# A change to a kernel

A Trainium2 kernel in Tile. Each change is traced through the code before it is run; then its result is given, and at the end why.

## The inputs

The reference program's inputs, by name, type and shape:

~~~text
x: float32 [4, 128, 64, 64]
L0_conv_pe: float32 [4096, 128]
L0_conv_norm_g: float32 [128]
L0_conv_norm_b: float32 [128]
L0_conv_conv1_w: float32 [128, 1, 3, 3]
L0_conv_conv1_b: float32 [128]
L0_conv_ca1_w: float32 [32, 128]
L0_conv_ca2_w: float32 [128, 32]
L0_conv_conv2_w: float32 [128, 1, 3, 3]
L0_conv_conv2_b: float32 [128]
L0_conv_head_w: float32 [1, 128]
L0_conv_head_b: float32 [1]
L0_conv_in_proj_w: float32 [512, 128]
L0_conv_conv1d_w: float32 [256, 4]
L0_conv_conv1d_b: float32 [256]
L0_conv_x_proj_w: float32 [40, 256]
L0_conv_dt_proj_w: float32 [256, 8]
L0_conv_dt_proj_b: float32 [256]
L0_conv_A_log: float32 [256, 16]
L0_conv_D: float32 [256]
L0_conv_out_proj_w: float32 [128, 256]
L1_conv_weight: float32 [128, 128, 3, 3]
L1_conv_bias: float32 [128]
L2_attn_rx_theta: float32 [8]
L2_attn_ry_theta: float32 [8]
L2_attn_w_comb: float32 [128, 128]
L2_attn_b_comb: float32 [128]
L2_attn_w1: float32 [512, 8]
L2_attn_b1: float32 [512]
L2_attn_w2: float32 [128, 512]
L2_attn_b2: float32 [128]
L2_attn_g1: float32 [128]
L2_attn_beta1: float32 [128]
L2_attn_g2: float32 [128]
L2_attn_beta2: float32 [128]
L2_ffn_gate_w: float32 [64, 128]
L2_ffn_gate_b: float32 [64]
L2_ffn_weight1: float32 [64, 129, 512]
L2_ffn_weight2: float32 [64, 513, 128]
L3_attn_Wq: float32 [128, 128]
L3_attn_bq: float32 [128]
L3_attn_Wk: float32 [128, 128]
L3_attn_bk: float32 [128]
L3_attn_Wv: float32 [128, 128]
L3_attn_bv: float32 [128]
L3_attn_Wo: float32 [128, 128]
L3_attn_bo: float32 [128]
L3_ffn_gate_w: float32 [64, 128]
L3_ffn_gate_b: float32 [64]
L3_ffn_weight1: float32 [64, 129, 512]
L3_ffn_weight2: float32 [64, 513, 128]
~~~

## The kernel

This version passes the check below. Parts that the changes do not touch are left out, as marked.

~~~python
import math
from contextlib import ExitStack
import concourse.bass as bass
import concourse.tile as tile
from concourse import mybir
from concourse.masks import make_identity
from concourse._compat import with_exitstack
F32 = mybir.dt.float32
F32R = mybir.dt.float32r
I32 = mybir.dt.int32
AF = mybir.ActivationFunctionType
ALU = mybir.AluOpType
AX = mybir.AxisListType
PSUM = bass.MemoryType.PSUM
P = 128
NB = 4
HW = 64
L = HW * HW
CH = 512
NCH = L // CH
NTT = L // P
# ... lines 22 to 24 left out
class Common:
    def __init__(self, tc, pool):
# ... lines 27 to 39 left out
        nc.vector.tensor_tensor(self.center, self.ident, self.mean, ALU.subtract)
# ... lines 41 to 46 left out
        self.col = pool.tile([P, 256], F32, name="col")
        nc.vector.tensor_copy(self.col, self.col_i)
        self.row = pool.tile([P, 2], F32, name="row")
        nc.vector.tensor_copy(self.row[:, 0:1], self.row_i)
        nc.vector.tensor_scalar(self.row[:, 1:2], self.row[:, 0:1], 128.0, None, ALU.add)
# ... lines 52 to 62 left out
    def same_block(self, name, shift):
# ... lines 64 to 67 left out
        nc.vector.tensor_scalar(t, c, r, None, ALU.is_equal)
        return t
    def mm(self, out, lhsT, rhs, start=True, stop=True):
        self.nc.tensor.matmul(out, lhsT, rhs, start=start, stop=stop)
    def layernorm(self, out, src, work, psum, g=None, b=None):
        nc = self.nc
        for _ in self.layernorm_steps(out, src, work, psum, g, b):
            pass
    def layernorm_steps(self, out, src, work, psum, g=None, b=None):
        nc = self.nc
        xc = psum.tile([P, CH], F32, name="ln_xc", tag="mm")
        self.mm(xc, self.center, src)
        sq = work.tile([P, CH], F32, name="ln_sq")
        nc.scalar.activation(sq, xc, AF.Square)
# ... lines 82 to 87 left out
        nc.scalar.activation(sd, vt[:, :, 0:1], AF.Sqrt, bias=self.eps5)
        nc.vector.reciprocal(sd, sd)
        rs = work.tile([P, CH // 32, 32], F32, name="ln_rs")
        nc.vector.transpose(rs, sd.to_broadcast([P, CH // 32, 32]))
        rs = rs.rearrange("p a b -> p (a b)")
        if g is None:
            nc.vector.tensor_tensor(out, xc, rs, ALU.mult)
        else:
            nc.vector.scalar_tensor_tensor(rs, xc, g, rs, ALU.mult, ALU.mult)
            nc.gpsimd.tensor_scalar(out, rs, b, None, ALU.add)
    def groupnorm_padded(self, xb, xp, small, psum):
        nc = self.nc
        st = small.tile([P, NCH, 6], F32, name="gn_st")
        for c in range(NCH):
# ... lines 102 to 104 left out
        mv = small.tile([P, 2], F32, name="gn_mv")
# ... lines 106 to 109 left out
        gm = small.tile([P, 1], F32, name="gn_gm")
        nc.vector.tensor_copy(gm, mp)
        d = small.tile([P, 1], F32, name="gn_d")
        nc.vector.tensor_tensor(d, mv[:, 0:1], gm, ALU.subtract)
        v2 = small.tile([P, 1], F32, name="gn_v2")
# ... lines 115 to 118 left out
        sd = small.tile([P, 1], F32, name="gn_sd")
        nc.scalar.activation(sd, vp, AF.Sqrt, bias=self.eps5)
        rs = small.tile([P, 1], F32, name="gn_rs")
        nc.vector.reciprocal(rs, sd)
        nc.gpsimd.memset(xp[:, 0, :], 0.0)
        nc.gpsimd.memset(xp[:, HW + 1, :], 0.0)
        nc.gpsimd.memset(xp[:, 1 : HW + 1, 0:1], 0.0)
        nc.gpsimd.memset(xp[:, 1 : HW + 1, HW + 1 : HW + 2], 0.0)
        off = small.tile([P, 1], F32, name="gn_off")
        nc.vector.scalar_tensor_tensor(off, gm, -1.0, rs, ALU.mult, ALU.mult)
        yield
        for c in range(NCH):
            nc.scalar.activation(
                xp[:, 1 + 8 * c : 9 + 8 * c, 1 : HW + 1],
                xb[:, c * CH : (c + 1) * CH].rearrange("p (y x) -> p y x", x=HW),
                AF.Identity,
                bias=off,
                scale=rs,
# ... lines 137 to 139 left out
    def conv3x3(self, ps, taps, xp, c):
        for k in range(9):
            ky, kx = divmod(k, 3)
            self.mm(
                ps.rearrange("p (y x) -> p y x", x=HW),
                taps[:, k, :],
                xp[:, 8 * c + ky : 8 * c + ky + 8, kx : kx + HW],
# ... lines 147 to 149 left out
    def cos(self, out, src, work, shape, name):
# ... lines 151 to 153 left out
        nc.vector.tensor_scalar(k, k, ROUND, None, ALU.subtract)
# ... lines 155 to 158 left out
        nc.scalar.activation(out, r, AF.Sin, bias=self.half_pi[: shape[0]], scale=-1.0)
# ... lines 160 to 163 left out
def matrix(nc, pool, m, name, k=1):
    rows, f = m.shape
    if k == 1:
        t = pool.tile([rows, f], F32, name=name)
        nc.sync.dma_start(out=t, in_=m)
    else:
        t = pool.tile([rows // k, k, f], F32, name=name)
        nc.sync.dma_start(out=t, in_=m.rearrange("(k p) f -> p k f", k=k))
    return t
def rows(nc, pool, v, name):
# ... lines 174 to 184 stand in the diff
        big = pool("l0_big", 1)
        small = pool("l0_small", 1)
        norm_g = column(nc, cst, w["norm_g"], "norm_g")
        norm_b = column(nc, cst, w["norm_b"], "norm_b")
        conv1_b = column(nc, cst, w["conv1_b"], "conv1_b")
        conv2_b = column(nc, cst, w["conv2_b"], "conv2_b")
        ca1_wT = matrix(nc, cst, w["ca1_wT"], "ca1_wT")
        ca2_wT = matrix(nc, cst, w["ca2_wT"], "ca2_wT")
# ... lines 193 to 199 stand in the diff
        a_neg = cst.tile([P, NQ, NG], F32, name="a_neg")
        for z in range(2):
            for q in range(NQ):
                nc.sync.dma_start(
                    out=a_neg[64 * z : 64 * z + 64, q, :].unsqueeze(2),
                    in_=w["A_log"][64 * q : 64 * q + 64, :].rearrange("d (g z) -> d g z", z=2)[:, :, z : z + 1],
                )
        d_skip = column(nc, cst, w["D"], "d_skip", 2)
        out_projT = matrix(nc, cst, w["out_proj_wT"], "out_projT", 2)
# ... lines 209 to 232 stand in the diff
        head_bc = cst.tile([P, P], F32, name="head_bc")
        nc.vector.tensor_scalar(head_bc, K.ones, head_w, None, ALU.mult)
        mask = cst.tile([96, 32], F32, name="mask")
        nc.vector.tensor_scalar(mask, K.col[0:96, 0:32], row32[0:96], None, ALU.is_equal)
        def depthwise(v, name):
# ... lines 238 to 244 left out
            nc.vector.tensor_tensor(
                m,
                mask.unsqueeze(1).to_broadcast([96, 12, 32]),
                t.rearrange("p g x -> p (g x)").unsqueeze(2).to_broadcast([96, 12, 32]),
                ALU.mult,
            )
# ... lines 251 to 261 stand in the diff
            return t
        def in_order(b, made, work, psum):
            xp = big.tile([P, HW + 2, HW + 2], F32, name="xp", tag=f"seq{b % 2}")
            yield from K.groupnorm_padded(image(b), xp, small, psum)
            fp = big.tile([P, HW + 2, HW + 2], F32, name="fp", tag="mid")
            nc.gpsimd.memset(fp[:, 0, :], 0.0)
            nc.gpsimd.memset(fp[:, HW + 1, :], 0.0)
            nc.gpsimd.memset(fp[:, 1 : HW + 1, 0:1], 0.0)
# ... lines 270 to 276 stand in the diff
                            out=t[32 * ky : 32 * ky + 32, g],
                            in_=img[32 * g : 32 * g + 32, 8 * c + ky : 8 * c + ky + 8, :].rearrange("p y x -> p (y x)"),
                        )
                return t
            def convolved(under, taps):
                ps = psum.tile([P, CH], F32, name="conv", tag="mm")
                for kx in range(3):
                    for g in range(4):
                        mm(
                            ps[32 * g : 32 * g + 32].rearrange("p (y x) -> p y x", x=HW),
                            taps[:, 3 * g + kx, :],
                            under[:, g].rearrange("p (y x) -> p y x", x=HW + 2)[:, :, kx : kx + HW],
                            start=kx == 0,
                            stop=kx == 2,
                        )
# ... lines 292 to 299 stand in the diff
                    AF.Gelu,
# ... lines 301 to 313 stand in the diff
            c1 = small.tile([32, 1], F32, name="c1")
            nc.scalar.activation(c1, c1p, AF.Relu)
            yield
            c2p = psum.tile([P, 1], F32, name="c2p", tag="mm")
            mm(c2p, ca2_wT, c1)
            ca = small.tile([P, 1], F32, name="ca")
            nc.scalar.activation(ca, c2p, AF.Sigmoid)
            sm = small.tile([P, 256], F32, name="sm")
            for c in range(NCH):
                inside = xp[:, 1 + 8 * c : 9 + 8 * c, 1 : HW + 1]
                rect = lambda t: t.rearrange("p (y x) -> p y x", x=HW)
                mp = psum.tile([P, CH], F32, name="pv_mean", tag="mm")
                mm(rect(mp), K.center, inside)
# ... lines 327 to 349 stand in the diff
                    AX.XY,
                    ALU.add,
                )
                yield
            beats = []
            for h in range(2):
                dg = small.tile([P, P], F32, name="dg")
# ... lines 357 to 364 stand in the diff
                yield
            rp = psum.tile([P, 256], F32, name="rank_ps", tag="mm")
            for h in range(2):
                mm(rp, K.ones, beats[h], start=h == 0, stop=h == 1)
            rank = small.tile([P, 256], F32, name="rank")
            nc.vector.tensor_copy(rank, rp)
            perm, perm_inv = [], []
            for h in range(2):
                dg = small.tile([P, P], F32, name="dg")
# ... lines 374 to 380 stand in the diff
                nc.vector.tensor_scalar(pi, rank, K.row[:, h : h + 1], None, ALU.is_equal)
                perm_inv.append(pi)
                yield
            xn = big.tile([P, 16, 256], F32, name="xn", tag="mid")
            for c in range(NCH):
                cols = slice(c * CH, (c + 1) * CH)
                pe = work.tile([P, CH], F32, name="pe", tag="sc")
                nc.sync.dma_start(out=pe, in_=w["peT"][:, cols])
                x1 = work.tile([P, CH], F32, name="x1", tag="pv")
                nc.gpsimd.tensor_tensor(
                    x1.rearrange("p (y x) -> p y x", x=HW),
                    pe.rearrange("p (y x) -> p y x", x=HW),
                    xp[:, 1 + 8 * c : 9 + 8 * c, 1 : HW + 1],
# ... lines 394 to 398 left out
                for a in range(2):
                    nc.scalar.activation(
                        xn[:, :, 16 * (2 * c + a) : 16 * (2 * c + a) + 16].rearrange("p (y x) b -> p y b x", x=4),
                        xl[:, a * 256 : (a + 1) * 256].rearrange("p (y b x) -> p y b x", y=4, x=4),
                        AF.Identity,
                        bias=norm_b,
                        scale=norm_g,
# ... lines 406 to 410 left out
            for o in range(0, 16, 2):
# ... lines 412 to 415 left out
                ts = work.tile([P, 4, P], F32, name="perm_s", tag="pv")
# ... lines 417 to 419 left out
                for j in range(4):
                    mm(pp[:, j // 2, :], ts[:, j, :], perm[j % 2], start=j % 2 == 0, stop=j % 2 == 1)
                nc.scalar.copy(by_rank[:, o : o + 2, :], pp)
                yield
            made.append((xq, perm_inv))
        def scan(seqs, others, work, psum, psbc, psex, psy):
            chunks = [(b, c) for b in range(NB) for c in range(NCH)]
            entered, gates, carries, ys = {}, {}, {}, {}
            def gate(n, d):
                b, c = chunks[n]
                if d == 0:
# ... lines 431 to 437 stand in the diff
                    for d in range(2):
                        gate(n - 1, d)
                    return
                b, c = chunks[n]
                xq, t0 = seqs[b][0], c * CH
                xc = work.tile([P, 2, CH], F32, name="xc")
                for d in range(2):
                    ps = psum.tile([P, CH], F32, name="xc_ps", tag="mm")
                    for k in range(4):
                        mm(
                            ps,
                            taps1d[:, k, d * P : (d + 1) * P],
                            xq[:, t0 + k : t0 + k + CH],
                            start=k == 0,
                            stop=k == 3,
                        )
                    nc.scalar.activation(xc[:, d, :], ps, AF.Silu, bias=conv1d_b[:, d : d + 1])
# ... lines 455 to 486 stand in the diff
                nc.gpsimd.tensor_tensor(dt, dt, e, ALU.add)
                yield
                nc.gpsimd.tensor_tensor(dtx, dt, xc, ALU.mult)
                twice = []
                for name, src in (("dt2", dt), ("dtx2", dtx)):
                    t = work.tile([P, NQ, CH], F32, name=name)
                    for z in range(2):
                        for a in range(2):
                            nc.sync.dma_start(
                                out=t[64 * z : 64 * z + 64].rearrange("p (h a) f -> p a h f", a=2)[:, a],
# ... lines 497 to 503 stand in the diff
                for d in range(2):
                    nc.vector.scalar_tensor_tensor(
                        xc[:, d, :], xc[:, d, :], d_skip[:, d : d + 1], yp[:, d, :], ALU.mult, ALU.add
                    )
                nc.gpsimd.tensor_tensor(xc, xc, sz, ALU.mult)
                yield
                op = psum.tile([P, CH], F32, name="out_ps", tag="mm")
# ... lines 511 to 521 stand in the diff
                for q in range(NQ):
                    h, a = divmod(q, 2)
# ... lines 524 to 537 stand in the diff
                    nc.vector.tensor_tensor(hs, dtx2, bb.unsqueeze(1).to_broadcast([P, NQ, CH]), ALU.mult)
                    for q in range(NQ):
                        ex = psex.tile([P, CH], F32, name="decay")
                        nc.scalar.activation(ex, dt2[:, q, :], AF.Exp, scale=a_neg[:, q, g : g + 1])
# ... lines 542 to 550 stand in the diff
                        nc.gpsimd.tensor_tensor(at, at, cs.unsqueeze(1).to_broadcast([P, 2, CH]), ALU.mult)
                    due = BESIDE * (NG * c + g) // (NG * NCH - NG - 1) if c > 0 or g > 1 else 0
                    if done < due:
                        next(beside, None)
# ... lines 555 to 563 stand in the diff
                        done += 1
                    if past is not None:
                        add(*past)
                        if g == 0:
                            leaving = leave(past[0])
                            next(leaving)
                    past = n, g, hs
            add(*past)
            for _ in leave(past[0]):
                pass
        def put_back(xb, om, perm_inv, prep, psum):
            by_rank = om.rearrange("p (r o) -> p o r", o=16)
            by_patch = xb.rearrange("p (a y b x) -> p y x a b", a=16, y=4, b=16, x=4)
            for o in range(0, 16, 2):
# ... lines 578 to 581 left out
                ts = prep.tile([P, 4, P], F32, name="perm_s", tag="pv")
                nc.scalar.copy(ts, tp)
# ... lines 584 to 587 left out
                for j in range(2):
                    y, x = divmod(o + j, 4)
                    at = by_patch[:, y, x]
                    nc.vector.tensor_tensor(
                        at, at, pp[:, j, :].rearrange("p (a b) -> p a b", b=16), ALU.add
                    )
                yield
        def convolve(b, xb, psum):
            xp = big.tile([P, HW + 2, HW + 2], F32, name="xp", tag=f"seq{b % 2}")
            yield from K.groupnorm_padded(xb, xp, small, psum)
            for c in range(NCH):
                ps = psum.tile([P, CH], F32, name="conv", tag="mm")
                K.conv3x3(ps, taps, xp, c)
                at = xb[:, c * CH : (c + 1) * CH]
                nc.vector.scalar_tensor_tensor(at, ps, bias, at, ALU.add, ALU.add)
                yield
            nc.sync.dma_start(out=xd[b], in_=xb)
# ... lines 605 to 609 left out
        seqs = []
        with (
            tc.tile_pool(name="l0_first", bufs=2) as work,
            tc.tile_pool(name="l0_ps", bufs=8, space=PSUM) as psum,
        ):
            for _ in in_order(0, seqs, work, psum):
                pass
        with (
            tc.tile_pool(name="l0_prep", bufs=1) as prep,
            tc.tile_pool(name="l0_scan", bufs=2) as work,
            tc.tile_pool(name="l0_ps", bufs=3, space=PSUM) as psum,
            tc.tile_pool(name="l0_psbc", bufs=1, space=PSUM) as psbc,
            tc.tile_pool(name="l0_psex", bufs=2, space=PSUM) as psex,
            tc.tile_pool(name="l0_psy", bufs=1, space=PSUM) as psy,
            tc.manual_schedule(engines={mybir.EngineType.PE}),
        ):
            def others(b):
                if b > 0:
                    yield from end(b - 1, seqs[b - 1], prep, psum)
                if b + 1 < NB:
                    yield from in_order(b + 1, seqs, prep, psum)
            scan(seqs, others, work, psum, psbc, psex, psy)
        with (
            tc.tile_pool(name="l0_last", bufs=2) as work,
            tc.tile_pool(name="l0_ps", bufs=8, space=PSUM) as psum,
        ):
            for _ in end(NB - 1, seqs[NB - 1], work, psum):
                pass
def layer2_attention(K, xd, dpool, w):
    nc, tc, mm = K.nc, K.tc, K.mm
    NH, HD = 16, 8
    NJ = 4
    BT = NTT // NJ
    scale = 1.0 / math.sqrt(HD)
    with ExitStack() as ctx:
        pool = lambda name, bufs, **kw: ctx.enter_context(tc.tile_pool(name=name, bufs=bufs, **kw))
        cst = pool("l2_const", 1)
# ... lines 647 to 655 left out
        w1T = matrix(nc, cst, w["w1T"], "w1T")
        w2T = matrix(nc, cst, w["w2T"], "w2T", 4)
# ... lines 658 to 660 left out
        w_comb = matrix(nc, cst, w["w_combT"], "w_comb")
        place = cst.tile([P, 4, 32], F32, name="place")
        nc.vector.memset(place, 0.0)
        row32 = K.shifted("row32", K.row_i, 1, (31, None, ALU.bitwise_and))
        for a in range(4):
            nc.vector.tensor_scalar(
                place[:, a, 0:HD], K.col[:, HD * a : HD * a + HD], row32, None, ALU.is_equal
# ... lines 668 to 670 left out
        nc.vector.tensor_scalar(
            quarter, K.col[:, 0:4].unsqueeze(2).to_broadcast([P, 4, HD]), row4, None, ALU.is_equal
        )
        head_d = dpool.tile([2, P, L], F32, name="head_d")
        value_d = dpool.tile([NH, 32, NJ - 1, 4, BT, HD], F32, name="value_d")
        num_d = dpool.tile([2, P, L], F32, name="num_d")
        den_d = dpool.tile([2, NH, L], F32, name="den_d")
        def in_turn(*stages):
            for n in range(NCH + len(stages) - 1):
                for k in reversed(range(len(stages))):
                    if 0 <= n - k < NCH:
                        stages[k](n - k)
        def prepare(b, big, work, psum):
# ... lines 684 to 692 left out
            def norm(c):
                cols = slice(c * CH, (c + 1) * CH)
                x = work.tile([P, CH], F32, name="x", bufs=4)
                nc.sync.dma_start(out=x, in_=xd[b][:, cols])
                K.layernorm(nrm[:, cols], x, work, psum)
            def products(c):
                tp = psum.tile([P, 4, P], F32, name="tok_t", tag="mm")
                for j in range(4):
                    at = c * CH + j * P
                    nc.tensor.transpose(tp[:, j, :], nrm[:, at : at + P], K.ident)
                phi = work.tile(shape, F32, name="phi")
                nc.vector.tensor_tensor(
                    phi.rearrange("p t h d -> p (t h) d"),
                    tp.rearrange("p j (h d) -> p (j h) d", d=HD),
                    theta.unsqueeze(1).to_broadcast([P, 4 * NH, HD]),
                    ALU.add,
                )
                cs = heads[c] = work.tile(shape, F32, name="cs", bufs=3)
                K.cos(cs, phi, work, shape, "cos")
                cc = lambda d: cs[:, :, :, d : d + 1].rearrange("p t h o -> p (t h) o")
# ... lines 713 to 719 left out
            def store(c):
                cs = heads[c]
                nc.scalar.copy(values[:, 4 * c : 4 * c + 4, :, 0:HD], cs)
                nc.gpsimd.tensor_copy(later[:, :, 4 * c : 4 * c + 4].rearrange("p h t d -> p t h d"), cs)
# ... lines 724 to 731 left out
                for j in range(4):
                    nc.tensor.transpose(tp[:, j, :], cs[:, j].rearrange("p h d -> p (h d)"), K.ident)
                tq = work.tile([P, CH], F32, name="tq", tag="phi")
                nc.scalar.copy(tq, tp.rearrange("p j t -> p (j t)"))
                rest = work.tile([P, CH], F32, name="rest", tag="cos_r")
                nc.vector.scalar_tensor_tensor(rest, tq, 4097.0, tq, ALU.mult, ALU.subtract)
                part = work.tile([P, 2, CH], F32, name="part")
                nc.vector.scalar_tensor_tensor(part[:, 0], tq, 4097.0, rest, ALU.mult, ALU.subtract)
                nc.gpsimd.tensor_tensor(part[:, 1], tq, part[:, 0], ALU.subtract)
# ... lines 741 to 745 left out
        def attention(qt, dsum, big, work, pssc, psctx, psacc):
# ... lines 747 to 749 left out
            def load(h):
                out = []
                for keys in (True, False):
# ... lines 753 to 755 left out
                    for p in range(2):
                        for c in range(2):
                            for k in range(4):
                                r = unit(p, c).start + HD * k
                                src = head_d[k // 2 if keys else k % 2, HD * h : HD * h + HD]
                                at = p if keys else c
# ... lines 762 to 798 left out
            def turn():
                r, h, j, i, td, _, sums = groups[0]
# ... lines 801 to 805 left out
                for g in range(4):
                    n = 4 * r + g
                    q, t = divmod(n, BT)
                    at = 32 * (4 * t + q)
# ... lines 810 to 821 left out
                at = accs[h][:, i - 1]
# ... lines 823 to 839 left out
            def weigh(h, j, m, exs):
                last = m == 4 * j + 3
                first = m == (4 * j + 4 if j < NJ - 1 else 4 * j)
                for p in range(2):
                    at = (h * NTT + 2 * m + p) * (HD + 1)
# ... lines 845 to 920 left out
        def feed_forward(b, nrm, dsum, work, psum):
# ... lines 922 to 932 left out
            def attended(c):
                _, num, den = loads[c]
# ... lines 935 to 950 left out
                at = nrm[:, c * CH : (c + 1) * CH]
# ... lines 952 to 958 left out
            def hidden(c):
# ... lines 960 to 964 left out
                fp = psum.tile([P, CH], F32, name="ffn_ps", tag="mm")
# ... lines 966 to 976 left out
        for b in range(NB):
            dsum = keep.tile([P, NTT, NH], F32, name="dsum")
            with tc.tile_pool(name="l2_big", bufs=1) as big:
                with (
                    tc.tile_pool(name="l2_prep", bufs=2) as work,
                    tc.tile_pool(name="l2_ps", bufs=8, space=PSUM) as psum,
                ):
                    nrm, qt = prepare(b, big, work, psum)
                with (
                    tc.tile_pool(name="l2_work", bufs=2) as work,
                    tc.tile_pool(name="l2_pssc", bufs=3, space=PSUM) as pssc,
                    tc.tile_pool(name="l2_psctx", bufs=1, space=PSUM) as psctx,
                    tc.tile_pool(name="l2_psacc", bufs=1, space=PSUM) as psacc,
# ... lines 990 to 992 left out
            with (
                tc.tile_pool(name="l2_ff", bufs=2) as work,
                tc.tile_pool(name="l2_ps", bufs=8, space=PSUM) as psum,
# ... lines 996 to 1014 left out
    for _ in in_turns(*parts):
        pass
def expert_ffn(K, xs, w, tag):
    nc, tc, mm = K.nc, K.tc, K.mm
    NE, HID, GE = 64, 512, 4
    NG = NE // GE
    NHC = HID // P
    with ExitStack() as ctx:
        pool = lambda name, bufs, **kw: ctx.enter_context(tc.tile_pool(name=f"{tag}_{name}", bufs=bufs, **kw))
        cst = pool("const", 1)
        wts = pool("wts", 2)
        tok = pool("tok", 1)
        work = pool("work", 2)
        psum = pool("ps", 6, space=PSUM)
        psacc = pool("psacc", 2, space=PSUM)
        def expert_weights(g):
            es = slice(g * GE, (g + 1) * GE)
            w1 = wts.tile([P, GE, HID], F32, name="w1")
# ... lines 1033 to 1052 left out
        spread = cst.tile([P, NB, P], F32, name="spread")
# ... lines 1054 to 1062 left out
        def weigh(pr):
# ... lines 1064 to 1068 left out
            def centred(n):
                xc = psum.tile([P, CH], F32, name="ln_xc", tag="mm")
# ... lines 1071 to 1111 left out
        def collect(pr):
# ... lines 1113 to 1135 left out
            ps = work.tile([P, P], F32, name="pool_s")
# ... lines 1137 to 1140 left out
            nc.scalar.copy(ts, tp)
# ... lines 1142 to 1154 left out
        group = lambda j: slice(32 * j, 32 * j + 32)
        one = lambda e: K.ident[0:NE, e : e + 1].to_broadcast([NE, 32])
        def hidden(g):
            w1, _ = ahead[g]
            hp = psum.tile([P, HID], F32, name="hid_ps", tag="mm")
            for j in range(GE):
                mm(hp[group(j), :], pooled[:, NB * (g * GE + j) : NB * (g * GE + j) + 32], w1[:, j, :], start=True, stop=False)
# ... lines 1162 to 1171 left out
        def answer(g):
            _, w2 = ahead[g]
# ... lines 1174 to 1181 left out
            if g + 2 < NG:
                ahead.append(expert_weights(g + 2))
        def place(g):
            for pr in range(2):
                for h in range(2):
                    mm(
                        ops[pr][64 * h : 64 * h + 64, :],
                        spread[:, 2 * pr + h, NE - GE * g : 2 * NE - GE * g],
                        answers[g],
                        start=g == 0,
                        stop=g == NG - 1,
                    )
        run(in_turn(NG, hidden, turn_hidden, answer, place))
        for pr in range(2):
            os_ = work.tile([P, P], F32, name="out_s")
            nc.vector.tensor_copy(os_, ops[pr])
            for c in range(NCH):
                cols = slice(c * CH, (c + 1) * CH)
                for h in range(2):
                    half = slice(64 * h, 64 * h + 64)
                    yp = psum.tile([P, CH], F32, name="y_ps", tag="mm")
                    mm(yp, os_[half, :], picks[pr][half, cols])
                    at = xs[2 * pr + h][:, cols]
                    nc.vector.tensor_tensor(at, at, yp, ALU.add)
def layer3_attention(K, xs, w):
    nc, tc, mm = K.nc, K.tc, K.mm
    HD = 16
    with ExitStack() as ctx:
        pool = lambda name, bufs, **kw: ctx.enter_context(tc.tile_pool(name=name, bufs=bufs, **kw))
        cst = pool("l3_const", 1)
        big = pool("l3_big", 2)
        work = pool("l3_work", 2)
        psum = pool("l3_ps", 7, space=PSUM)
# ... lines 1215 to 1218 left out
        wq = matrix(nc, cst, w["Wq"], "wq")
        wo = matrix(nc, cst, w["Wo"], "wo")
# ... lines 1221 to 1235 left out
        def summed(b):
# ... lines 1237 to 1239 left out
            def norm(c):
                cols = slice(c * CH, (c + 1) * CH)
                K.layernorm(nrm[:, cols], xs[b][:, cols], work, psum)
            def keys(c):
                k1 = work.tile([P, 4, P], F32, name="k1")
                v = vs[(b * NCH + c) % 3]
                for i in range(2):
                    kv = psum.tile([P, 2, 2 * P], F32, name="kv", tag="mm")
                    for j in range(2):
                        at = c * CH + (2 * i + j) * P
                        mm(kv[:, j, :], nrm[:, at : at + P], wkv)
                    nc.vector.tensor_tensor(
                        k1[:, 2 * i : 2 * i + 2],
                        kv[:, :, 0:P],
                        bk1.unsqueeze(1).to_broadcast([P, 2, P]),
                        ALU.add,
                    )
                    nc.scalar.copy(v[:, 2 * i : 2 * i + 2, 0:P], kv[:, :, P : 2 * P])
                e = work.tile([P, 4, P], F32, name="e_k")
                nc.scalar.activation(e, k1, AF.Exp, bias=less1)
                feature(e, e, k1)
                phis[c] = e, v
            def add(c):
                ph, v = phis.pop(c)
# ... lines 1264 to 1266 left out
            yield from in_turn(NCH, norm, keys, add)
# ... lines 1268 to 1275 left out
        def answered(b):
            nrm, kvh, ksh = kept.pop(b)
            phis, vns = {}, {}
            def queries(c):
# ... lines 1280 to 1282 left out
                nc.scalar.activation(q1, qp, AF.Identity, bias=bq1)
                e = phis[c] = work.tile([P, CH], F32, name="e_q")
                nc.scalar.activation(e, qp, AF.Exp, bias=bq)
                feature(e, e, q1)
            def weighed(c):
                ph = phis.pop(c)
# ... lines 1289 to 1298 left out
                nc.vector.transpose(z, rd.to_broadcast([P, CH // 32, 2, HD]))
                vn = vns[c] = work.tile([P, CH], F32, name="vn")
                nc.vector.tensor_tensor(vn, z.rearrange("p a h d -> p (a h d)"), np_, ALU.mult)
            def give(c):
                op = psum.tile([P, CH], F32, name="o_ps", tag="mm")
                mm(op, wo, vns.pop(c))
                at = xs[b][:, c * CH : (c + 1) * CH]
                nc.vector.scalar_tensor_tensor(at, op, bo, at, ALU.add, ALU.add)
            return in_turn(NCH, queries, weighed, give)
# ... lines 1308 to 1311 left out
def kernel_body(ctx: ExitStack, tc: tile.TileContext, w: dict, out: bass.AP):
    nc = tc.nc
    cpool = ctx.enter_context(tc.tile_pool(name="const", bufs=1))
    dpool = ctx.enter_context(tc.tile_pool(name="dram", bufs=1, space=bass.MemoryType.DRAM))
    K = Common(tc, cpool)
# ... lines 1317 to 1323 stand in the diff
    for b in range(NB):
        t = xpool.tile([P, L], F32, name=f"x{b}")
        nc.sync.dma_start(out=t, in_=xd[b])
        xs.append(t)
    expert_ffn(K, xs, of("L2_ffn_"), "f2")
    layer3_attention(K, xs, of("L3_attn_"))
    expert_ffn(K, xs, of("L3_ffn_"), "f3")
# ... lines 1331 to 1363 left out
def kernel(**inputs):
# ... lines 1365 to 1372 left out
    out = nc.dram_tensor("out_0", (NB, P, HW, HW), F32, kind="ExternalOutput").ap()
# ... lines 1374 to 1377 left out
~~~

## The check

Each version is built for the chip and then run in the instruction-level simulator with its race detector on. The run must end, and the outputs must be finite and agree with the reference within bounds. A version can fail by a data race, a semaphore race, a deadlock, NaN or inf, wrong values, a read of memory that it has not written, or a refusal by the build. The simulator fills memory that was never written with NaN and refuses most reads of bytes that still belong to an earlier tile. Tile gives a tile its slot at its first write; tiles of one tag take their slots in the order in which the code first writes them, while other ready work may be reordered; a deadlock over slots is found when the kernel is built.

## Change 1, to the kernel above

~~~diff
--- before.py
+++ after.py
@@ -174,11 +174,11 @@
     t = pool.tile([P, v.shape[0]], F32, name=name)
     nc.sync.dma_start(out=t, in_=v.partition_broadcast(P))
     return t
-def layers01(K, xd, w, w1):
+def layers01(K, xd, dpool, w, w1):
     nc, tc, mm = K.nc, K.tc, K.mm
     DS = 16
     NQ, NG = 4, DS // 2
-    BESIDE = 132
+    BESIDE = 140
     with ExitStack() as ctx:
         pool = lambda name, bufs, **kw: ctx.enter_context(tc.tile_pool(name=name, bufs=bufs, **kw))
         cst = pool("l0_const", 1)
@@ -193,7 +193,7 @@
         head_w = column(nc, cst, w["head_w"], "head_w")
         head_b = rows(nc, cst, w["head_b"], "head_b")
         nc.vector.tensor_scalar(head_b, head_b, 0.5, None, ALU.mult)
-        in_projT = matrix(nc, cst, w["in_proj_wT"], "in_projT")
+        z_projT = matrix(nc, cst, w["in_proj_wT"][:, 256:512], "z_projT")
         conv1d_b = column(nc, cst, w["conv1d_b"], "conv1d_b", 2)
         dt_projT = matrix(nc, cst, w["dt_proj_wT"], "dt_projT")
         dt_b = column(nc, cst, w["dt_proj_b"], "dt_b", 2)
@@ -209,24 +209,27 @@
         taps = cst.tile([P, 9, P], F32, name="taps")
         nc.sync.dma_start(out=taps, in_=w1["weightT"])
         bias = column(nc, cst, w1["bias"], "bias")
-        x_projT = cst.tile([P, 2, P], F32, name="x_projT")
+        x_projT = cst.tile([P, 2, 80], F32, name="x_projT")
         nc.vector.memset(x_projT, 0.0)
-        for at, rows_ in ((0, slice(0, 24)), (32, slice(0, 24)), (72, slice(24, 40)), (104, slice(24, 40))):
+        for at, rows_ in ((0, slice(0, 24)), (64, slice(24, 40))):
             nc.sync.dma_start(
                 out=x_projT[:, :, at : at + rows_.stop - rows_.start],
                 in_=w["x_proj_wT"].rearrange("(k p) f -> p k f", k=2)[:, :, rows_],
             )
         row32 = K.shifted("row32_0", K.row_i, 1, (31, None, ALU.bitwise_and))
-        state = cst.tile([P, DS], F32, name="state")
-        nc.vector.tensor_scalar(state, K.col[:, 8 : 8 + DS], row32, None, ALU.is_equal)
-        spread = cst.tile([P, DS, 64], F32R, name="spread")
-        nc.vector.tensor_copy(spread, state.unsqueeze(2).to_broadcast([P, DS, 64]))
+        state = cst.tile([32, DS], F32, name="state")
+        nc.vector.tensor_scalar(state, K.col[0:32, 8 : 8 + DS], row32[0:32], None, ALU.is_equal)
+        spread = cst.tile([32, DS, 64], F32, name="spread")
+        nc.vector.tensor_copy(spread, state.unsqueeze(2).to_broadcast([32, DS, 64]))
+        c_d = dpool.tile([2, DS, CH], F32, name="c_d")
         pair = cst.tile([P, 64], F32, name="pair")
         nc.vector.tensor_tensor(pair, K.ident[:, 0:64], K.ident[:, 64:128], ALU.add)
+        in_projT = small.tile([P, 256], F32, name="in_projT", tag="rank")
+        nc.sync.dma_start(out=in_projT, in_=w["in_proj_wT"][:, 0:256])
         taps1d = cst.tile([P, 4, 256], F32, name="taps1d")
         nc.sync.dma_start(out=taps1d, in_=w["conv1d_wT"].partition_broadcast(P))
         nc.vector.tensor_tensor(
-            taps1d, taps1d, in_projT[:, 0:256].unsqueeze(1).to_broadcast([P, 4, 256]), ALU.mult
+            taps1d, taps1d, in_projT.unsqueeze(1).to_broadcast([P, 4, 256]), ALU.mult
         )
         nc.scalar.activation(a_neg, a_neg, AF.Exp)
         nc.vector.tensor_scalar(a_neg, a_neg, -1.0, None, ALU.mult)
@@ -251,11 +254,6 @@
             return m
         deep1 = depthwise(w["conv1_w"], "deep1")
         deep2 = depthwise(w["conv2_w"], "deep2")
-        before = []
-        for h in range(2):
-            t = cst.tile([P, 256], F32, name=f"before{h}")
-            nc.vector.tensor_scalar(t, K.col, K.row[:, h : h + 1], None, ALU.is_gt)
-            before.append(t)
         def image(b):
             t = big.tile([P, L], F32, name="xb", tag="mid")
             nc.sync.dma_start(out=t, in_=w["x"][b].rearrange("c h w -> c (h w)"))
@@ -270,7 +268,7 @@
             nc.gpsimd.memset(fp[:, 1 : HW + 1, HW + 1 : HW + 2], 0.0)
             fsum = small.tile([P, NCH], F32, name="fsum")
             def gather(img, c):
-                t = work.tile([96, 4, 8 * (HW + 2)], F32, name="under")
+                t = work.tile([96, 4, 8 * (HW + 2)], F32, name="under", bufs=2)
                 for ky in range(3):
                     for g in range(4):
                         nc.sync.dma_start(
@@ -292,8 +290,9 @@
                 return ps
             under = gather(xp, 0)
             yield
+            unders = [under, gather(xp, 1)]
             for c in range(NCH):
-                ps = convolved(under, deep1)
+                ps = convolved(unders.pop(0), deep1)
                 nc.scalar.activation(
                     fp[:, 1 + 8 * c : 9 + 8 * c, 1 : HW + 1],
                     ps.rearrange("p (y x) -> p y x", x=HW),
@@ -301,13 +300,13 @@
                     bias=conv1_b,
                     accum_out=fsum[:, c : c + 1],
                 )
-                if c + 1 < NCH:
-                    under = gather(xp, c + 1)
+                if c + 2 < NCH:
+                    unders.append(gather(xp, c + 2))
                 yield
             favg = small.tile([P, 1], F32, name="favg")
             nc.vector.tensor_reduce(favg, fsum, AX.X, ALU.add)
             nc.vector.tensor_scalar(favg, favg, 1.0 / L, None, ALU.mult)
-            under = gather(fp, 0)
+            unders = [gather(fp, 0), gather(fp, 1)]
             yield
             c1p = psum.tile([32, 1], F32, name="c1p", tag="mm")
             mm(c1p, ca1_wT, favg)
@@ -327,23 +326,23 @@
                 sq = work.tile([P, CH], F32, name="ln_sq")
                 nc.scalar.activation(sq, mp, AF.Square)
                 yield
-                ps = convolved(under, deep2)
+                ps = convolved(unders.pop(0), deep2)
                 f2 = work.tile([P, CH], F32, name="f2", tag="ln_xc")
                 nc.scalar.activation(f2, ps, AF.Gelu, bias=conv2_b, scale=ca)
-                if c + 1 < NCH:
-                    under = gather(fp, c + 1)
+                if c + 2 < NCH:
+                    unders.append(gather(fp, c + 2))
                 yield
                 vp = psum.tile([P, CH], F32, name="pv_var", tag="mm")
                 mm(vp, K.var1, sq)
                 pv = work.tile([P, CH], F32, name="pv")
                 nc.scalar.activation(pv, vp, AF.Tanh, scale=5.0)
+                yield
                 hp = psum.tile([P, CH], F32, name="head", tag="mm")
                 mm(hp, head_bc, f2)
                 sc = work.tile([P, CH], F32, name="sc")
                 nc.scalar.activation(sc, hp, AF.Tanh, bias=head_b, scale=0.5)
                 yield
-                nc.vector.tensor_scalar(pv, pv, 3.0 / 7.0, None, ALU.mult)
-                nc.vector.tensor_tensor(sc, sc, pv, ALU.add)
+                nc.vector.scalar_tensor_tensor(sc, pv, 3.0 / 7.0, sc, ALU.mult, ALU.add)
                 nc.vector.tensor_reduce(
                     sm[:, 32 * c : 32 * c + 32].rearrange("p (a b) -> p a b", b=16),
                     sc.rearrange("p (a y b x) -> p a b y x", a=2, y=4, b=16, x=4),
@@ -357,8 +356,10 @@
                 nc.vector.tensor_tensor(dg, sm[:, h * P : (h + 1) * P], K.ident, ALU.mult)
                 cl = small.tile([P, 1], F32, name="cl")
                 nc.vector.tensor_reduce(cl, dg, AX.X, ALU.add)
-                eq = small.tile([P, 256], F32, name="eq")
-                nc.vector.scalar_tensor_tensor(eq, sm, cl, before[h], ALU.is_equal, ALU.mult)
+                before = small.tile([P, 256], F32, name="before")
+                nc.vector.tensor_scalar(before, K.col, K.row[:, h : h + 1], None, ALU.is_gt)
+                eq = small.tile([P, 256], F32, name="eq", tag="rank")
+                nc.vector.scalar_tensor_tensor(eq, sm, cl, before, ALU.is_equal, ALU.mult)
                 bt = small.tile([P, 256], F32, name=f"beats{h}")
                 nc.vector.scalar_tensor_tensor(bt, sm, cl, eq, ALU.is_lt, ALU.add)
                 beats.append(bt)
@@ -374,7 +375,7 @@
                 nc.vector.tensor_tensor(dg, rank[:, h * P : (h + 1) * P], K.ident, ALU.mult)
                 cl = small.tile([P, 1], F32, name="cl")
                 nc.vector.tensor_reduce(cl, dg, AX.X, ALU.add)
-                pm = small.tile([P, 256], F32, name=f"perm{h}")
+                pm = small.tile([P, 256], F32, name=f"perm{h}", tag=f"beats{h}")
                 nc.vector.tensor_scalar(pm, K.col, cl, None, ALU.is_equal)
                 perm.append(pm)
                 pi = small.tile([P, 256], F32, name=f"perm_inv{h}", bufs=2)
@@ -431,7 +432,7 @@
                     gates[n] = work.tile([P, 2, CH], F32, name="sz", bufs=1)
                 zp = psum.tile([P, CH], F32, name="z_ps", tag="mm")
                 at = c * CH + 3
-                mm(zp, in_projT[:, 256 + d * P : 256 + (d + 1) * P], seqs[b][0][:, at : at + CH])
+                mm(zp, z_projT[:, d * P : (d + 1) * P], seqs[b][0][:, at : at + CH])
                 nc.scalar.activation(gates[n][:, d, :], zp, AF.Silu)
             def enter(n):
                 if n == len(chunks):
@@ -455,32 +456,26 @@
                     if n > 0:
                         gate(n - 1, d)
                 yield
-                bp = psum.tile([P, CH], F32, name="dbc_ps", tag="mm")
+                bp = psum.tile([80, CH], F32, name="dbc_ps", tag="mm")
                 for d in range(2):
                     mm(bp, x_projT[:, d, :], xc[:, d, :], start=d == 0, stop=d == 1)
-                dbc = work.tile([P, CH], F32, name="dbc", bufs=1)
+                dbc = work.tile([80, CH], F32, name="dbc")
                 nc.scalar.copy(dbc, bp)
-                part = work.tile([P, CH], F32, name="part", tag="sp_u", bufs=1)
-                nc.vector.scalar_tensor_tensor(part, dbc, 4097.0, dbc, ALU.mult, ALU.subtract)
-                bc = work.tile([P, CH], F32R, name="bc")
-                nc.vector.scalar_tensor_tensor(bc, dbc, 4097.0, part, ALU.mult, ALU.subtract)
-                for r in (32, 96):
-                    low = slice(r, r + 32)
-                    nc.gpsimd.tensor_tensor(bc[low], dbc[low], bc[low].bitcast(F32), ALU.subtract)
+                nc.sync.dma_start(out=c_d[n % 2], in_=dbc[64:80])
                 yield
                 dt = work.tile([P, 2, CH], F32, name="dt", bufs=1)
                 u = work.tile([P, 2, CH], F32, name="sp_u", bufs=1)
+                dtx = work.tile([P, 2, CH], F32, name="dtx", bufs=1)
+                e = dtx
                 for d in range(2):
                     up = psum.tile([P, CH], F32, name="dt_ps", tag="mm")
                     mm(up, dt_projT[:, d * P : (d + 1) * P], dbc[0:8, :])
-                    nc.scalar.activation(u[:, d, :], up, AF.Identity, bias=dt_b[:, d : d + 1])
-                dtx = work.tile([P, 2, CH], F32, name="dtx", bufs=1)
-                e = dtx
-                nc.vector.scalar_tensor_tensor(e, u, -1.0, u, ALU.mult, ALU.min)
-                nc.scalar.activation(e, e, AF.Exp)
+                    nc.scalar.activation(u[:, d, :], up, AF.Relu, bias=dt_b[:, d : d + 1])
+                    nc.scalar.activation(e[:, d, :], up, AF.Abs, bias=dt_b[:, d : d + 1])
+                nc.scalar.activation(e, e, AF.Exp, scale=-1.0)
                 nc.scalar.activation(dt, e, AF.Ln, bias=1.0)
                 yield
-                nc.vector.scalar_tensor_tensor(dt, u, 0.0, dt, ALU.max, ALU.add)
+                nc.vector.tensor_tensor(dt, u, dt, ALU.add)
                 nc.vector.tensor_scalar(u, e, 1.0, 1.0, ALU.add, ALU.subtract)
                 nc.gpsimd.tensor_tensor(e, e, u, ALU.subtract)
                 yield
@@ -497,7 +492,7 @@
                                 in_=src[64 * a : 64 * a + 64],
                             )
                     twice.append(t)
-                entered[n] = xc, bc, *twice
+                entered[n] = xc, dbc, *twice
             def leave(n):
                 b, c = chunks[n]
                 xc, sz, yp = entered.pop(n)[0], gates.pop(n), ys.pop(n)
@@ -511,11 +506,17 @@
                 for d in range(2):
                     mm(op, out_projT[:, d, :], xc[:, d, :], start=d == 0, stop=d == 1)
                 nc.scalar.copy(seqs[b][0][:, c * CH : (c + 1) * CH], op)
-            def spread_to(n, g, k):
-                k = slice(64 * k, 64 * k + 64)
-                t = psbc.tile([P, CH], F32, name="bc_ps")
-                mm(t, spread[k, 2 * g : 2 * g + 2, :].rearrange("p s r -> p (s r)"), entered[n][1][k])
+            def spread_b(n, g):
+                t = psbc.tile([P, CH], F32, name="b_ps")
+                mm(t, spread[:, 2 * g : 2 * g + 2, :].rearrange("p s r -> p (s r)"), entered[n][1][0:32])
                 return t
+            def spread_c(n, g):
+                cs = work.tile([P, CH], F32, name="c_sb", bufs=3)
+                for z in range(2):
+                    nc.sync.dma_start(
+                        out=cs[64 * z : 64 * z + 64], in_=c_d[n % 2, 2 * g + z].partition_broadcast(64)
+                    )
+                return cs
             def add(n, g, hs):
                 if g == 0:
                     ys[n] = psy.tile([P, 2, CH], F32, name="y_ps")
@@ -524,14 +525,14 @@
                     mm(ys[n][64 * a : 64 * a + 64, h, :], pair, hs[:, q, :], start=g == 0, stop=g == NG - 1)
             for _ in enter(0):
                 pass
-            bb = spread_to(0, 0, 0)
+            bb, cs = spread_b(0, 0), spread_c(0, 0)
             past, leaving = None, iter(())
             for n, (b, c) in enumerate(chunks):
                 if c == 0:
                     carry = small.tile([P, NG, NQ], F32, name="carry", bufs=2)
                     nc.vector.memset(carry, 0.0)
                     beside, done = others(b), 0
-                _, bc, dt2, dtx2 = entered[n]
+                dt2, dtx2 = entered[n][2:]
                 coming = enter(n + 1)
                 for g in range(NG):
                     hs = work.tile([P, NQ, CH], F32, name="hs", bufs=3)
@@ -542,9 +543,6 @@
                         nc.vector.tensor_tensor_scan(
                             hs[:, q, :], ex, hs[:, q, :], carry[:, g, q : q + 1], ALU.mult, ALU.add
                         )
-                    cb = spread_to(n, g, 1)
-                    cs = work.tile([P, CH], F32, name="c_sb")
-                    nc.scalar.copy(cs, cb)
                     nc.gpsimd.tensor_copy(carry[:, g, :].unsqueeze(2), hs[:, :, CH - 1 : CH])
                     for i in range(2):
                         at = hs[:, 2 * i : 2 * i + 2, :]
@@ -555,9 +553,10 @@
                         done += 1
                     if g + 1 < NG or n + 1 < len(chunks):
                         m = NG * n + g + 1
-                        bb = spread_to(*divmod(m, NG), 0)
+                        bb, cs = spread_b(*divmod(m, NG)), spread_c(*divmod(m, NG))
+                    if g > 1:
+                        next(leaving, None)
                     if g > 0:
-                        next(leaving, None)
                         next(coming, None)
                     while done < due:
                         next(beside, None)
@@ -1317,7 +1316,7 @@
     def of(prefix):
         return {k[len(prefix) :]: v for k, v in w.items() if k.startswith(prefix)}
     xd = [dpool.tile([P, L], F32, name=f"xd{b}") for b in range(NB)]
-    layers01(K, xd, {"x": w["x"], **of("L0_conv_")}, of("L1_conv_"))
+    layers01(K, xd, dpool, {"x": w["x"], **of("L0_conv_")}, of("L1_conv_"))
     layer2_attention(K, xd, dpool, of("L2_attn_"))
     xpool = ctx.enter_context(tc.tile_pool(name="x", bufs=1))
     xs = []
~~~

### Trace

1. The hunks, in order.
- Signature gains `dpool`; `BESIDE` 132 to 140.
- `in_projT` splits into `z_projT` [P,256] in `cst` and `in_projT` [P,256] in `small`, tag `rank`.
- `x_projT` shrinks to 80 columns; `state` and `spread` cover 32 partitions in F32; `c_d` is a DRAM tile [2,16,512].
- `before{h}` leaves `cst`; `before` is made in `small`; `eq` shares `rank`; `perm{h}` shares `beats{h}`.
- `under` gets `bufs=2`, with gathers two ahead.
- The head stage gains a yield and a fused add.
- `gate` reads `z_projT`.
- `enter`: `dbc` is [80,CH] with two slots, `part`/`bc` go, C rows go to `c_d`, softplus uses Relu and Abs.
- `spread_to` becomes `spread_b` (PSUM `b_ps`) and `spread_c` (DMA into `c_sb`, 3 slots).
- The second `next(leaving, None)` moves from `g > 0` to `g > 1`.

2. Are the new rows right? Source rows 0:24 go to 0..23 and rows 24:40 to 64..79. `dbc[0:8]` is dt, 8..23 is B, 64..79 is C. `state[p,s]` is 1 where p = 8+s, so s=0 picks row 8 and s=15 row 23. Rows 24..31 of `dbc` are zero, because `nc.vector.memset(x_projT, 0.0)` covers those columns. Both operands of the B product start at partition 0 with 32 rows. For group g, output partitions 0..63 hold state 2g and 64..127 hold 2g+1; `c_d[n % 2, 2 * g + z]` into `cs[64 * z : 64 * z + 64]` gives the same split. Closed.

3. Is `c_d` overwritten too early? Chunk n+1 is written during chunk n (second call of `coming`, g=2) at index (n+1)%2. The last read of that half, for (n-1, g=7), is issued at (n-1, g=6). The first reads of n+1 come at (n, g=7), after its write in the code. Both are accesses to a tile, so the dependency is recorded. `cs` for m is used in step m only, and the next one is made in that step: at most two of three slots. Closed.

4. Is `entered[n+1]` set when `spread_b(n+1, 0)` asks at g=7? Yields in `enter`: after xc, after dbc, after Ln, after `e - u`, after `dt + e`; the sixth call ends it. Calls happen at g=1..6, and the spread at g=7 precedes the seventh. Closed. `dbc` of n is last read at (n, g=6), and n+1 fills the other slot. Closed.

5. Softplus: Relu(v) + ln(1 + exp(-|v|)), with `scale=-1.0` on Exp after Abs. Previously min(-u,u) = -|u|. Same value. ScalarE reads PSUM `up` legally. Closed.

6. Shared tags in `small`. `in_projT` is last read by the `taps1d` product, before any `eq`. `eq` is consumed by `bt` before `rank` is written. `perm0` is first written after the `rp` matmuls that read both `beats`. `rp` and `rank` precede it in the code. Closed.

7. `unders`: at c the list holds c and c+1. c is popped and convolved, then c+2 is gathered: two slots. For c=6, 7 nothing is gathered. The `fp` gathers come after all eight Gelu writes. Closed. The extra slot is 4*528*4 = 8448 bytes; about 5504 bytes are saved elsewhere (1024 in_proj, 384 x_proj, 1024 before, 1024 eq, 2048 perm), and the scan pool balances at zero. Net about +2944; the total cannot be formed.

8. `BESIDE`: one more yield for each of eight head chunks, 132 + 8 = 140. Divisor 8*8-8-1 = 55; due reaches 140 at c=6, g=7, before `enter` of the next image at c=7, g=1. Closed.

9. Now `leave`. Its first part, at g=0 of chunk n+1, reads `yp` and `sz` and writes xc(n). The second part, `mm(op, out_projT[:, d, :], xc[:, d, :], ...)`, is the last reader of xc(n). It was issued at g=1 ahead of `next(coming, None)`; now it is issued at g=2. At g=1 `coming` runs the first part of `enter(n+2)`: `xc = work.tile([P, 2, CH], F32, name="xc")`, written by the Silu activations. The pool `l0_scan` has `bufs=2`, and xc has no override. Live then: xc(n), awaiting `op`; xc(n+1), needed by its own `leave`. xc(n+2) is a third tile, so its first write waits for the `op` matmuls.

10. Does that wait close a cycle? PE is under `tc.manual_schedule`, so its order is the code's. PE issues conv group d=0 into `xc_ps`, gate z0, conv group d=1, gate z1, then beside work, then `op` at g=2. All use tag `mm`, with three slots (`l0_ps`, bufs=3). Both `xc_ps` tiles stay held, since their reading activations wait for the xc slot. z0 and z1 pass one after the other through the third slot: the `sz` slot was freed at g=0. With nothing else held, `op` takes that third slot and the knot opens. Not by itself a deadlock.

11. What else can hold an `mm` slot between g=1 and `op`? In `layernorm_steps`, `xc = psum.tile(..., tag="mm")` is read at the end by `tensor_tensor(out, xc, rs, ...)` or the g form, and `rs` comes from `vt`, made from a second product. The allocation of `vt` and the call from `in_order` (394 to 398) are left out. The xn loop makes `x1`, then uses `xl`, and the body is a generator, so stepping it inside the loop fits the printed parts.

12. Does such a norm meet the window? Printed yields before the xn loop come to roughly 64, if groupnorm yields once per chunk. Beside the first image's scan about 24 of the steps are for xn, three per chunk, on steps 67 to 90. At c=4: due is 81 after g=0; step 82 precedes `coming`, 83 and 84 follow it, and 85 runs at g=2 before `next(leaving)`. These lie mid-phase. If `ln_xc` is live on entry, slots are `ln_xc`, `xc_ps`0, `xc_ps`1, and z1 has none. If it starts inside, it takes the third slot and its variance product has none. Either way PE stops before `op`, `op` frees xc(n), and xc(n) frees the `xc_ps` tiles: a cycle, found in the build.

13. A second effect of the moved call. At (b, c=0), beside work begins at g=2: due = 140*2//55 = 5. The single `if done < due: next(beside, None)` stands before `next(leaving)`. So `end(b-1)` starts before the copy `nc.scalar.copy(seqs[b][0][:, c * CH : (c + 1) * CH], op)` for chunk 7 of image b-1 is issued. `put_back` reads `by_rank[..., o]` across all of r, chunk 7 included. If no yield precedes its first transposes (605 to 609 left out), it reads old sequence values: finite and wrong. Previously the copy was issued at g=1, just ahead of `g > 1`.

14. Weighing. Both faults stem from `if g > 1: next(leaving, None)`. The stale read needs a completed run. The slot cycle comes earlier, at the build, and does not depend on timing since PE order is fixed; its only uncertainty is the left-out norm lines. The forecast is a deadlock over `xc` and the `mm` slots, with wrong values next.

Verdict before the run: it deadlocks (chance of passing: 8 in 100).

### Result

The version deadlocked.

~~~text
DeadlockException: Deadlock detected!
Tile carry_7621 (needed by I-7622, InstMemset from kernel.py::533) is waiting for a slot of tag 'carry' (without tag= or offset=, a tile's tag is its name) of pool 'l0_small' (bufs=2); all of that tag's slots are held by carry_1209, carry_4288.
Tile xq_3278 (needed by I-3279, InstMemset from kernel.py::410) is waiting for a slot of tag 'seq1' of pool 'l0_big' (bufs=1); all of that tag's slots are held by xp_1297.
Tile xp_4670 (needed by I-4793, InstMemset from kernel.py::123) is waiting for a slot of tag 'seq0' of pool 'l0_big' (bufs=1); all of that tag's slots are held by xq_1029.
Tile before_6505 (needed by I-6506, InstTensorScalarPtr from kernel.py::360) is waiting for a slot of tag 'before' (without tag= or offset=, a tile's tag is its name) of pool 'l0_small' (bufs=1); all of that tag's slots are held by before_6495.
Tile xb_4383 (needed by I-4384, InstDMACopy from kernel.py::259) is waiting for a slot of tag 'mid' of pool 'l0_big' (bufs=1); all of that tag's slots are held by xn_2792.
Tile x1_3230 (needed by I-3231, InstTensorTensor from kernel.py::391) is waiting for a slot of tag 'pv' of pool 'l0_prep' (bufs=1); all of that tag's slots are held by x1_3155.
Tile xc_3099 (needed by I-3105, InstActivation from kernel.py::455) is waiting for a slot of tag 'xc' (without tag= or offset=, a tile's tag is its name) of pool 'l0_scan' (bufs=2); all of that tag's slots are held by xc_2259, xc_2673.
Tile z_ps_3116 (needed by I-3117, InstMatmult from kernel.py::71) is waiting for a slot of tag 'mm' of pool 'l0_ps' (bufs=3); all of that tag's slots are held by ln_xc_3090, xc_ps_3100, xc_ps_3110.
Tile decay_3199 (needed by I-3200, InstActivation from kernel.py::542) is waiting for a slot of tag 'decay' (without tag= or offset=, a tile's tag is its name) of pool 'l0_psex' (bufs=2); all of that tag's slots are held by decay_3193, decay_3196.
[cut]
~~~

## Trying a fix

Steps 9 to 12 found this: `z_ps_3116` is z1, the `mm` slots are held by `ln_xc_3090`, `xc_ps_3100` and `xc_ps_3110`, and `xc_3099` waits behind `xc_2259` and `xc_2673`. `op` must precede `coming` at g=1, which also cures step 13. The message is cut.

~~~diff
--- before.py
+++ after.py
@@ -555,7 +555,6 @@
                         m = NG * n + g + 1
                         bb, cs = spread_b(*divmod(m, NG)), spread_c(*divmod(m, NG))
-                    if g > 1:
+                    if g > 0:
                         next(leaving, None)
-                    if g > 0:
                         next(coming, None)
                     while done < due:
~~~

At g=1 the `op` matmuls now come before the new chunk's `xc_ps`, so the oldest `xc` can be freed while the norm still holds `ln_xc`. The copy of chunk 7 again precedes `end`, whose first step is at g=2. No buffer is added. The risk left is a fault hidden behind the deadlock: the rows through `c_d`, or the shared tags. The rows and the tags were counted in steps 2, 3 and 6 without a fault, so a pass is likely. Chance of passing: 87 in 100.

The patched version passed the check.

The run confirms that the restored order removes the deadlock and that the rest of the change passes; the patched version was not run on a chip. The patch cures the fault. It gives up the later call of `leave`. A third slot for `xc` would also end the wait for it, if its 4096 bytes fit, and with step 13's order left. Step 13's stale read, which rests on left-out lines, was never run alone.

## Why change 1 failed

The rule comes from the slot counts and the fixed PE order: the last reader of a rotating tile, where it is itself PE work, has to be issued before PE work whose completion depends on that tile's slot, if that work can fill the PSUM slots on the way.

Before the change, `next(leaving, None)` stood directly ahead of `next(coming, None)` under the same `if g > 0`, so two `xc` slots were enough whatever norm was under way.

On a chip. The build stops while the instructions are being ordered, so no program exists and nothing reaches a chip.

The trace in hindsight. The forecast was right, by the real cause. Steps 9 to 12 decided it, and their slot argument holds, with the case "slots are `ln_xc`, `xc_ps`0, `xc_ps`1, and z1 has none" as the one that occurred. Recounted: 8448 - 5504 = 2944, a divisor of 55, and due 81, 5 and 140 all hold.

Steps 11 and 12 rested on left-out norm lines and a rough yield count. The message settles that a norm held its slot. Step 13's stale read depends on left-out lines and was not run. The patched version does not have it: the copy is issued at g=1, before beside work starts at g=2.

To carry over. When a change delays the last reader of a rotating tile past the code that starts a later tile of the same tag, count the live tiles against `bufs`. With PE order fixed, also count which `mm` tiles interleaved generators hold across that window.
